# A change to a kernel

A Trainium2 kernel in raw Bass. Each change is traced through the code before it is run; then its result is given, and at the end why.

## The inputs

From the reference program:

~~~python
kernel_name = 'mk_cond_resid_d1_seqx_r4_1c5ae6'
~~~

The reference program's inputs, by name, type and shape:

~~~text
x: float32 [128, 64, 256]
cond_1024: float32 [128, 256]
L0_cond_w_q: float32 [256, 256]
L0_cond_b_q: float32 [256]
L0_cond_w_k: float32 [256, 256]
L0_cond_b_k: float32 [256]
L0_cond_w_v: float32 [256, 256]
L0_cond_b_v: float32 [256]
L0_cond_w_o: float32 [256, 256]
L0_cond_b_o: float32 [256]
L0_cond_w_f1: float32 [256, 1024]
L0_cond_b_f1: float32 [1024]
L0_cond_w_f2: float32 [1024, 256]
L0_cond_b_f2: float32 [256]
L0_cond_w_ada: float32 [256, 1536]
L0_cond_b_ada: float32 [1536]
~~~

## The kernel

This version passes the check below. Parts that the changes do not touch are left out, as marked.

~~~python
import math
from contextlib import ExitStack
import numpy as np
import concourse.bass as bass
from concourse import mybir
F32 = mybir.dt.float32
BF16 = mybir.dt.bfloat16
F16 = mybir.dt.float16
ALU = mybir.AluOpType
ACT = mybir.ActivationFunctionType
AX = mybir.AxisListType
P = 128
EPS = 1e-7
EPS2 = 1e-14
LN_TINY = 1e-18
LN_EPS = 1e-6
MAX_ARG = float(np.float32(1.0 - 1e-5))
AM = 0.5 * math.log((1 + MAX_ARG) / (1 - MAX_ARG))
QK_UP = 64.0
SERIES_BELOW = 0.25
def _beta(a, b):
    return math.exp(math.lgamma(a) + math.lgamma(b) - math.lgamma(a + b))
def after(eng, sem, count):
    if isinstance(count, int) and count <= 0:
        return
    eng.wait_ge(sem, count)
def build(nc, x, cond, w_q, b_q, w_k, b_k, w_v, b_v, w_o, b_o, w_f1, b_f1, w_f2, b_f2, w_ada, b_ada, out):
    B, S, D = x.shape
    FF = w_f1.shape[1]
    H = 16
    HD = D // H
    C = D // P
    FC = FF // P
    TB = P // S
    T = B // TB
    HALF = T // 2
    RATIO = _beta(HD / 2, 0.5) / _beta(D / 2, 0.5)
    G = H // 2
    VW = HD + 1
    NF = 3 * H + 3
    SCALE = 1.0 / math.sqrt(HD)
    assert TB == 2 and C == 2 and H == 16 and HD == 16
    with ExitStack() as ctx:
        def sb(name, shape, dt=F32):
            return ctx.enter_context(nc.sbuf_tensor(name, shape, dt))
        def ps(name, shape):
            return ctx.enter_context(nc.psum_tensor(name, shape, F32))
        def sem(name):
            return ctx.enter_context(nc.semaphore(name))
        mod_dram = nc.dram_tensor("mod_rows", (B, 6 * D), F32).ap()
# ... lines 51 to 53 left out
        at = [0]
        def scratch(n):
            at[0] += n
            return flat[:, at[0] - n:at[0]]
# ... lines 58 to 80 left out
        arrays = sb("arrays", [P, 26, T])
        stats = sb("stats", [P, T, 4])
        mod = sb("mod", [P, 2, 2 * D])
        gate = sb("gate", [P, 2, D])
        lnx = sb("lnx", [P, D])
        t = sb("t", [P, D])
        tT = sb("tT", [P, 2, C, P])
        u = sb("u", [P, 2, 3 * D])
        usq = sb("usq", [P, 3 * D])
        ss_t = sb("ss_t", [P, 2])
        rt = sb("rt", [P, 2])
        ct = sb("ct", [P, 2])
        hs = sb("hs", [P, NF])
        lnh = sb("lnh", [P, NF])
        y0 = sb("y0", [P, NF])
        nw = sb("nw", [P, 4, NF])
        roots = sb("roots", [P, NF])
        rlim = sb("rlim", [P, 3])
        fac = sb("fac", [P, 3 * H])
        qk = sb("qk", [P, 2 * D])
        qk4 = sb("qk4", [P, 2, H, 4, HD], F16)
        v = sb("v", [P, 2, H, TB, VW])
        qkT = sb("qkT", [P, 2, G, P], F16)
        pT = sb("pT", [P, 2, G, S])
        rden = sb("rden", [S, H, TB])
        o = sb("o", [S, TB, H, HD])
        oT = sb("oT", [P, C, P])
        z = sb("z", [P, D])
        st = sb("st", [P, 4])
        junk = sb("junk", [P, 4, D], BF16)
        c_fac = sb("c_fac", [P, NF])
        c_lim = sb("c_lim", [P, 3])
        c_three = sb("c_three", [P, NF])
        c_mhalf = sb("c_mhalf", [P, 2])
        c_half = sb("c_half", [P, 2])
        c_one = sb("c_one", [P, 2])
        c_two = sb("c_two", [P, 2])
        c_eps2 = sb("c_eps2", [P, 2])
        c_tiny = sb("c_tiny", [P, 1])
# ... lines 120 to 131 left out
        rh = sb("rh", [P, 2])
        rf = sb("rf", [P, 2])
        cf = sb("cf", [P, 2])
        parts = sb("parts", [P, 3, 2])
        den = sb("den", [P, 3, 2])
        qf = sb("qf", [P, 2])
        hh = sb("hh", [P, 3, 2])
        ch = sb("ch", [P, 2])
        ca = sb("ca", [P, 2])
        fst = sb("fst", [P, 3, 2])
        fin = sb("fin", [P, 11, 2])
        na = sb("na", [P, 2])
        th = sb("th", [P, 2])
        al2 = sb("al2", [P, 2])
        be2 = sb("be2", [P, 2])
        junk2 = wqkv[:, :, :].rearrange("p c n -> p (c n)")[:, 0:4 * D].bitcast(BF16).rearrange(
            "p (a j d) -> p a j d", a=4, j=2)
        p_t = ps("p_t", [P, 512])
        p_o = ps("p_o", [P, 1024])
        p_oz = ps("p_oz", [P, 512])
        p_qkv = ps("p_qkv", [P, 1024])
        p_s = ps("p_s", [P, 1024])
        s_bank = [p_s[:, 0:512], p_s[:, 512:1024], p_o[:, 0:512], p_o[:, 512:1024]]
        p_qkT = p_s[:, :].bitcast(F16).rearrange("p (a g n) -> p a g n", a=2, g=G)
        cond_in = sem("cond_in"); wada_in = sem("wada_in"); bada_in = sem("bada_in")
        w1_in = sem("w1_in"); w2_in = sem("w2_in"); b1_in = sem("b1_in")
        wqkv_in = sem("wqkv_in"); rows_in = sem("rows_in")
        x_in = [sem(f"x_in{k}") for k in range(8)]
        ident_made = sem("ident_made"); ident16_made = sem("ident16_made"); consts_made = sem("consts_made")
        condT_psum = sem("condT_psum"); condT_made = sem("condT_made")
        ada_psum = sem("ada_psum"); ada_made = sem("ada_made"); ada_plus = sem("ada_plus")
        ada_stored = sem("ada_stored")
        w1T_psum = sem("w1T_psum"); w1T_made = sem("w1T_made"); b1rep_made = sem("b1rep_made")
        ffw_psum = sem("ffw_psum"); ffw_made = sem("ffw_made")
        zeros_set = sem("zeros_set")
        bn_done = sem("bn_done")
        vec_step = sem("vec_step"); vec_asks = sem("vec_asks"); act_answers = sem("act_answers")
        mod_in = [sem(f"mod_in{k}") for k in range(2)]
        gate_in = [sem(f"gate_in{k}") for k in range(2)]
        ln_half = sem("ln_half"); t_ready = sem("t_ready"); t_squared = sem("t_squared")
        rt_ready = sem("rt_ready"); ln_rows = sem("ln_rows"); ct_ready = sem("ct_ready")
        tT_psum = sem("tT_psum"); tT_ready = sem("tT_ready")
        qkv_psum = sem("qkv_psum"); u_ready = sem("u_ready"); u_squared = sem("u_squared")
        heads_summed = sem("heads_summed"); rows_summed = sem("rows_summed"); roots_ready = sem("roots_ready"); rlim_ready = sem("rlim_ready")
        ln_taken = sem("ln_taken"); y0_ready = sem("y0_ready"); newton = sem("newton"); fac_ready = sem("fac_ready")
        qk_ready = sem("qk_ready"); high_ready = sem("high_ready"); low_ready = sem("low_ready"); again_ready = sem("again_ready"); v_ready = sem("v_ready")
        qkT_psum = sem("qkT_psum"); qkT_ready = sem("qkT_ready")
        s_psum = sem("s_psum"); p_ready = sem("p_ready")
        o_psum = sem("o_psum"); rden_ready = sem("rden_ready"); o_ready = sem("o_ready")
        oT_psum = sem("oT_psum"); oT_ready = sem("oT_ready")
        z_psum = sem("z_psum"); z_ready = sem("z_ready"); zg_ready = sem("zg_ready")
        xg_summed = sem("xg_summed"); z_squared = sem("z_squared"); zg_squared = sem("zg_squared")
        stats_kept = sem("stats_kept")
        factors_made = sem("factors_made")
        mod2_in = [sem(f"mod2_in{k}") for k in range(2)]
        gate2_in = [sem(f"gate2_in{k}") for k in range(2)]
        xa_ready = sem("xa_ready"); x1_ready = sem("x1_ready"); ln2_half = sem("ln2_half")
        t2_ready = sem("t2_ready"); t2_squared = sem("t2_squared"); rt2_ready = sem("rt2_ready"); rh_ready = sem("rh_ready"); rf_ready = sem("rf_ready"); cf_ready = sem("cf_ready"); parts_ready = sem("parts_ready"); den_step = sem("den_step")
        ct2_ready = sem("ct2_ready"); t2T_psum = sem("t2T_psum"); t2T_ready = sem("t2T_ready")
        ff_psum = sem("ff_psum"); qf_ready = sem("qf_ready"); hh_half = sem("hh_half"); hh_scaled = sem("hh_scaled"); hh_ready = sem("hh_ready")
        ch_ready = sem("ch_ready"); ca_ready = sem("ca_ready")
        f1_ready = sem("f1_ready"); ff_ready = sem("ff_ready"); fg_ready = sem("fg_ready")
        ff_squared = sem("ff_squared"); fg_squared = sem("fg_squared"); xf_summed = sem("xf_summed")
        fin_step = sem("fin_step"); na_ready = sem("na_ready"); th_ready = sem("th_ready")
# ... lines 196 to 199 left out
        def row(k):
            return arrays[:, k, :]
        x_t = x.rearrange("(t b) s d -> (b s) t d", b=TB)
        out_t = out.rearrange("(t b) s d -> (b s) t d", b=TB)
        def bcast(vec, n):
            return vec.rearrange("(a n) -> a n", a=1).broadcast_to([P, n])
        def mod_rows(i, lo, hi, b):
            return mod_dram[bass.ds(TB * i + b, 1), lo:hi].broadcast_to([S, hi - lo])
        L_A, L_B, L_C, L_D, L_E, L_H, L_L = 0, 1, 2, 3, 4, 5, 6
        FIRST = 8
        M_A, M_B, M_C = 0, 1, 2
        FIRST2 = 4
        FIN_STEPS = 11
        def run_slots(eng, slot, first, items, slots):
            for s in range(first):
                slot(s // 2, s % 2)
            with eng.Fori(first // 2, items // 2) as h:
                slot(h, 0)
                slot(h, 1)
            for s in range(items, slots):
                slot(s // 2, s % 2)
        def count(n):
            return min(n, T) if isinstance(n, int) else n
        def run_tiles(eng, slot):
            run_slots(eng, slot, FIRST, T, T + L_L)
        def run_pairs(eng, slot):
            run_slots(eng, slot, FIRST2, HALF, HALF + M_C)
        def on(h, off, lag, items=T):
            return not isinstance(h, int) or 0 <= 2 * h + off - lag < items
        def on2(h, off, lag):
            return on(h, off, lag, HALF)
        block = ctx.enter_context(nc.Block())
        @block.sync
        def _(sp):
            sp.dma_start(condr, cond[:, :]).then_inc(cond_in, 16)
            sp.dma_start(wada, w_ada.rearrange("(c p) n -> p c n", p=P)).then_inc(wada_in, 16)
            sp.dma_start(bada, bcast(b_ada, 6 * D)).then_inc(bada_in, 16)
            for k in range(8):
                n = T // 8
                sp.dma_start(x_all[:, n * k:n * k + n, :], x_t[:, n * k:n * k + n, :]).then_inc(x_in[k], 16)
            sp.wait_ge(ada_plus, 2)
            sp.dma_start(mod_dram[:, :], ada).then_inc(ada_stored, 16)
            sp.wait_ge(ada_stored, 16)
            def slot(h, off):
                if on(h, off, L_A):
                    i, k = 2 * h + off, off % 2
                    after(sp, t_ready, i - 1)
                    for b in range(TB):
                        sp.dma_start(mod[S * b:S * b + S, k, 0:2 * D], mod_rows(i, 0, 2 * D, b)).then_inc(mod_in[k], 16)
                if on(h, off, L_H):
                    i, k = 2 * h + off - L_H, (off - L_H) % 2
                    after(sp, zg_ready, i - 1)
                    for b in range(TB):
                        sp.dma_start(gate[S * b:S * b + S, k, :], mod_rows(i, 2 * D, 3 * D, b)).then_inc(gate_in[k], 16)
            run_tiles(sp, slot)
            def slot2(h, off):
                if on2(h, off, M_A):
                    i = 2 * h + off - M_A
                    after(sp, t2_ready, 2 * i)
                    for j in range(2):
                        for b in range(TB):
                            sp.dma_start(mod[S * b:S * b + S, j, :], mod_rows(2 * i + j, 3 * D, 5 * D, b)).then_inc(mod2_in[j], 16)
                if on2(h, off, M_B):
                    i = 2 * h + off - M_B
                    after(sp, fg_ready, 2 * i)
                    for j in range(2):
                        for b in range(TB):
                            sp.dma_start(gate[S * b:S * b + S, j, :], mod_rows(2 * i + j, 5 * D, 6 * D, b)).then_inc(gate2_in[j], 16)
                if on2(h, off, M_C):
                    i = 2 * h + off - M_C
                    sp.wait_ge(out_ready, 2 * i + 2)
                    sp.dma_start(out_t[:, bass.ds(2 * i, 2), :], x_all[:, bass.ds(2 * i, 2), :]).then_inc(out_stored, 16)
            sp.wait_ge(t_ready, T)
            sp.wait_ge(zg_ready, T)
            run_pairs(sp, slot2)
            sp.wait_ge(out_stored, 16 * HALF)
        @block.gpsimd
        def _(pool):
# ... lines 278 to 300 left out
            pool.dma_start(b2[:, :], bcast(b_f2, D)).then_inc(rows_in, 16)
            def token_root(i, k):
                pool.wait_ge(t_squared, i + 1)
                after(pool, ct_ready, i - 1)
                pool.tensor_tensor(rt[:, k:k + 1], ss_t[:, k:k + 1], c_mhalf[:, 0:1], ALU.pow).then_inc(rt_ready, 1)
            def head_roots(i):
                pool.wait_ge(y0_ready, i + 1)
                pool.wait_ge(rows_summed, i + 1)
                after(pool, roots_ready, i)
                pool.tensor_tensor(nw[:, 0, :], y0[:, :], y0[:, :], ALU.mult).then_inc(newton, 1)
                pool.wait_ge(newton, 4 * i + 1)
                pool.tensor_tensor(nw[:, 1, :], nw[:, 0, :], hs[:, :], ALU.mult).then_inc(newton, 1)
                pool.wait_ge(newton, 4 * i + 2)
                pool.tensor_tensor(nw[:, 2, :], nw[:, 1, :], c_three[:, :], ALU.subtract).then_inc(newton, 1)
                pool.wait_ge(newton, 4 * i + 3)
                pool.tensor_tensor(nw[:, 3, :], nw[:, 2, :], y0[:, :], ALU.mult).then_inc(newton, 1)
                pool.wait_ge(newton, 4 * i + 4)
                after(pool, fac_ready, i)
                pool.tensor_tensor(roots[:, :], nw[:, 3, :], c_fac[:, :], ALU.mult).then_inc(roots_ready, 1)
            def low_parts(i):
                pool.wait_ge(high_ready, i + 1)
                pool.wait_ge(qk_ready, 2 * i + 2)
                after(pool, qkT_psum, i)
                low = bass.AP(qk4[:, :, :, :, :].tensor, 2 * HD, [[8 * H * HD, P], [4 * H * HD - HD, 2], [4 * HD, H], [1, HD]])
                pool.tensor_tensor(low, qk[:, :].rearrange("p (a h d) -> p a h d", a=2, d=HD), qk4[:, :, :, 0, :],
                                   ALU.subtract).then_inc(low_ready, 1)
            def keep_stats(i):
                pool.wait_ge(z_squared, i + 1)
                pool.wait_ge(zg_squared, i + 1)
                pool.wait_ge(xg_summed, i + 1)
                pool.tensor_copy(stats[:, bass.ds(i, 1), :].rearrange("p a n -> p (a n)"), st[:, :]).then_inc(stats_kept, 1)
            def slot(h, off):
                if on(h, off, L_E):
                    low_parts(2 * h + off - L_E)
                if on(h, off, L_C):
                    token_root(2 * h + off - L_C, (off - L_C) % 2)
                if on(h, off, L_D):
                    head_roots(2 * h + off - L_D)
                if on(h, off, L_L):
                    keep_stats(2 * h + off - L_L)
            run_tiles(pool, slot)
            def token_roots2(i, k):
                pool.wait_ge(t2_squared, 2 * i + 2)
                after(pool, ct2_ready, i)
                pool.tensor_tensor(rt2[:, :], ss2[:, :], c_mhalf[:, :], ALU.pow).then_inc(rt2_ready, 1)
            def inner_roots(i):
                pool.wait_ge(hh_ready, i + 1)
                after(pool, ch_ready, i)
                pool.tensor_tensor(rh[:, :], hh[:, 1, :], c_mhalf[:, :], ALU.pow).then_inc(rh_ready, 1)
            def output_factors(i):
                step = [FIN_STEPS * i]
                def op(k, a, b, f):
                    pool.tensor_tensor(fin[:, k, :], a, b, f).then_inc(fin_step, 1)
                    step[0] = step[0] + 1
                    pool.wait_ge(fin_step, step[0])
                    return fin[:, k, :]
# ... lines 357 to 380 left out
            def add_x(i, j):
                n = 2 * i + j
                pool.wait_ge(yo_ready, n + 1)
                xt = x_all[:, bass.ds(n, 1), :].rearrange("p a d -> p (a d)")
                pool.tensor_tensor(xt, xt, yo[:, j, :], ALU.add).then_inc(out_ready, 1)
# ... lines 386 to 398 left out
        def _(act):
# ... lines 400 to 409 left out
            def rsq():
                asked[0] += 1
                act.wait_ge(vec_asks, asked[0])
                act.activation(row(W1_), row(W0), ACT.Ln).then_inc(ln_rows, 1)
                rsqs[0] += 1
                act.wait_ge(ln_rows, rsqs[0])
                act.activation(row(W2_), row(W1_), ACT.Exp, scale=-0.5).then_inc(act_answers, 1)
            def elementwise(f, src, dst):
                asked[0] += 1
                act.wait_ge(vec_asks, asked[0])
                act.activation(row(dst), row(src), f).then_inc(act_answers, 1)
# ... lines 421 to 426 left out
            def high_parts(i):
                act.wait_ge(qk_ready, 2 * i + 2)
                after(act, qkT_psum, i)
                after(act, low_ready, i)
                after(act, again_ready, 2 * i)
                act.activation(qk4[:, :, :, 0, :], qk[:, :].rearrange("p (a h d) -> p a h d", a=2, d=HD), ACT.Copy).then_inc(high_ready, 1)
            def evac_qkT(i):
                act.wait_ge(qkT_psum, i + 1)
                after(act, s_psum, i)
                act.activation(qkT[:, :, :, :].rearrange("p a g n -> p (a g n)"), p_s[:, :].bitcast(F16), ACT.Copy).then_inc(qkT_ready, 1)
            def evac_oT(i):
                act.wait_ge(oT_psum, i + 1)
                after(act, z_psum, i)
                act.activation(oT[:, :, :].rearrange("p c n -> p (c n)"), p_oz[:, 0:D], ACT.Copy).then_inc(oT_ready, 1)
            def evac_tT(i, k):
                act.wait_ge(tT_psum, i + 1)
                after(act, qkv_psum, i - 1)
                act.activation(tT[:, k, :, :].rearrange("p c n -> p (c n)"), p_t[:, 0:D], ACT.Copy).then_inc(tT_ready, 1)
            def square_u(i, k):
                act.wait_ge(u_ready, i + 1)
                after(act, heads_summed, i)
                act.activation(usq[:, :], u[:, k, :], ACT.Square).then_inc(u_squared, 1)
            def square_t(i, k):
                act.wait_ge(t_ready, i + 1)
                after(act, rt_ready, i - 1)
                after(act, t_squared, i)
                act.activation(junk[:, 0, :], t[:, :], ACT.Square, accum_out=ss_t[:, k:k + 1]).then_inc(t_squared, 1)
            def inverse_norms(i):
                act.wait_ge(rows_summed, i + 1)
                after(act, y0_ready, i)
                act.activation(lnh[:, :], hs[:, :], ACT.Ln, bias=c_tiny[:, 0:1]).then_inc(ln_taken, 1)
                act.wait_ge(ln_taken, i + 1)
                after(act, roots_ready, i)
                act.activation(y0[:, :], lnh[:, :], ACT.Exp, scale=-0.5).then_inc(y0_ready, 1)
            def square_z(i):
                act.wait_ge(z_ready, i + 1)
# ... lines 463 to 469 left out
            def exp_scores(i):
                act.wait_ge(s_psum, i + 1)
                after(act, o_psum, i)
                act.activation(pT[:, :, :, :].rearrange("p e g n -> p (e g n)"), p_s[:, :],
                               ACT.Exp, scale=SCALE / (QK_UP * QK_UP)).then_inc(p_ready, 1)
            def slot(h, off):
                if on(h, off, L_H):
                    evac_qkT(2 * h + off - L_H)
                if on(h, off, L_B):
                    evac_tT(2 * h + off - L_B, (off - L_B) % 2)
                if on(h, off, L_D):
                    square_u(2 * h + off - L_D, (off - L_D) % 2)
                if on(h, off, L_L):
                    evac_oT(2 * h + off - L_L)
                if on(h, off, L_E):
                    high_parts(2 * h + off - L_E)
                if on(h, off, L_H):
                    exp_scores(2 * h + off - L_H)
                if on(h, off, L_D):
                    inverse_norms(2 * h + off - L_D)
                if on(h, off, L_A):
                    square_t(2 * h + off - L_A, (off - L_A) % 2)
                if on(h, off, L_L):
                    square_z(2 * h + off - L_L)
            run_tiles(act, slot)
            rsq()
# ... lines 496 to 501 left out
            def scale_x(i, j):
                n = 2 * i + j
                after(act, x1_ready, n - 1)
                act.activation(xa[:, j, :], x_all[:, bass.ds(n, 1), :].rearrange("p a d -> p (a d)"), ACT.Copy,
                               scale=arrays[:, ALPHA, bass.ds(n, 1)]).then_inc(xa_ready, 1)
            def square_t2(i, j, k):
                n = 2 * i + j
                act.wait_ge(t2_ready, n + 1)
                after(act, rt2_ready, i)
                after(act, t2_squared, n - 1)
                act.activation(junk2[:, 0, j, :], t2[:, k, j, :], ACT.Square, accum_out=ss2[:, j:j + 1]).then_inc(t2_squared, 1)
            def evac_t2T(i, k):
                act.wait_ge(t2T_psum, i + 1)
                after(act, ff_psum, 2 * (i - 1))
                act.activation(t2T[:, k, :, :, :].rearrange("p j c n -> p (j c n)"), p_t[:, :], ACT.Copy).then_inc(t2T_ready, 1)
            def square_ff(i, j):
                n = 2 * i + j
                act.wait_ge(ff_ready, n + 1)
                after(act, parts_ready, 3 * i)
                after(act, ff_squared, n - 1)
                act.activation(junk2[:, 1, j, :], ff[:, j, :], ACT.Square, accum_out=fst[:, 0, j:j + 1]).then_inc(ff_squared, 1)
            def square_fg(i, j):
                n = 2 * i + j
                act.wait_ge(fg_ready, n + 1)
                after(act, fg_squared, n - 1)
                act.activation(junk2[:, 2, j, :], fg[:, j, :], ACT.Square, accum_out=fst[:, 1, j:j + 1]).then_inc(fg_squared, 1)
            def tanh_norm(i):
                act.wait_ge(na_ready, i + 1)
                after(act, parts_ready, 3 * i)
                act.activation(th[:, :], na[:, :], ACT.Tanh).then_inc(th_ready, 1)
            def scale_x1(i, j):
                n = 2 * i + j
                act.wait_ge(al2_ready, i + 1)
                after(act, yo_ready, n - 1)
                act.activation(xo[:, j, :], g_all[:, bass.ds(n, 1), :].rearrange("p a d -> p (a d)"), ACT.Copy,
                               scale=al2[:, j:j + 1]).then_inc(xo_ready, 1)
# ... lines 538 to 559 left out
        def _(pe):
# ... lines 561 to 583 left out
            def inner_sum(dst, lhs, rhs):
                for fc in range(FC):
                    mm = pe.matmul(dst, lhs(fc), rhs(fc), start=fc == 0, stop=fc == FC - 1)
                return mm
# ... lines 588 to 599 left out
            def transpose_t(i):
                pe.wait_ge(t_ready, i + 1)
                after(pe, tT_ready, i)
                for c in range(C):
                    mm = pe.transpose(p_t[:, c * P:c * P + P], t[:, c * P:c * P + P], ident[:, :])
                mm.then_inc(tT_psum, 1)
# ... lines 606 to 613 left out
            def output_waits(i):
                pe.wait_ge(o_ready, 2 * i + 2)
                after(pe, z_ready, i)
            def transpose_o(i):
                for c in range(C):
                    for b in range(TB):
                        mm = pe.transpose(p_oz[:, c * P + b * S:c * P + b * S + S],
                                          o[:, b, c * G:c * G + G, :].rearrange("p h d -> p (h d)"), ident[0:S, 0:S])
                mm.then_inc(oT_psum, 1)
            def project_o(i):
                pe.wait_ge(oT_ready, i + 1)
                for c in range(C):
                    mm = pe.matmul(p_oz[:, 0:D], oT[:, c, :], wo[:, c, :], start=c == 0, stop=c == C - 1)
                mm.then_inc(z_psum, 1)
            def scores_wait(i):
                pe.wait_ge(qkT_ready, i + 1)
            def scores(i):
                for g in range(G):
                    for e in range(2):
                        rows = slice(64 * e, 64 * e + 64)
                        for b in range(TB):
                            tok = slice(S * b, S * b + S)
                            col = 512 * e + S * g
                            mm = pe.matmul(p_s[tok, col:col + S], qkT[rows, 1, g, tok], qkT[rows, 0, g, tok], start=True, stop=True,
                                           skip_group_check=True)
                mm.then_inc(s_psum, 1)
            def qkv(i, k, a):
                if a == 0:
                    pe.wait_ge(tT_ready, i + 1)
                    after(pe, u_ready, i)
                for c in range(C):
                    mm = pe.matmul(p_qkv[:, a * D:a * D + D], tT[:, k, c, :], wqkv[:, c, a * D:a * D + D], start=c == 0, stop=c == C - 1)
                return mm
            def attend(i, k):
                pe.wait_ge(p_ready, i + 1)
                pe.wait_ge(v_ready, 2 * i + 2)
                after(pe, o_ready, 2 * i)
                for n in range(H):
                    col = 512 * (n // G) + n % G * TB * VW
                    mm = pe.matmul(p_o[0:S, col:col + TB * VW], pT[:, n % 2, n // 2, :],
                                   v[:, k, n, :, :].rearrange("p b n -> p (b n)"), start=True, stop=True)
                mm.then_inc(o_psum, 1)
            def slot(h, off):
                if on(h, off, L_H):
                    transpose_qk(2 * h + off - L_H)
                if on(h, off, L_B):
                    transpose_t(2 * h + off - L_B)
                if on(h, off, L_C):
                    i, k = 2 * h + off - L_C, (off - L_C) % 2
                    qkv(i, k, 0)
                if on(h, off, L_L):
                    output_waits(2 * h + off - L_L)
                if on(h, off, L_C):
                    qkv(i, k, 1)
                if on(h, off, L_L):
                    transpose_o(2 * h + off - L_L)
                if on(h, off, L_H):
                    scores_wait(2 * h + off - L_H)
                if on(h, off, L_C):
                    qkv(i, k, 2).then_inc(qkv_psum, 1)
                if on(h, off, L_H):
                    scores(2 * h + off - L_H)
                if on(h, off, L_L):
                    project_o(2 * h + off - L_L)
                if on(h, off, L_H):
                    attend(2 * h + off - L_H, (off - L_H) % 2)
            run_tiles(pe, slot)
            def transpose_t2(i, k):
                pe.wait_ge(t2_ready, 2 * i + 2)
                after(pe, t2T_ready, i)
                for m in range(4):
                    mm = pe.transpose(p_t[:, m * P:m * P + P], t2[:, k, m // 2, (m % 2) * P:(m % 2) * P + P], ident[:, :])
                mm.then_inc(t2T_psum, 1)
# ... lines 687 to 689 left out
                after(pe, hh_ready, i - 1)
                bank = (p_qkv, p_s)[k]
                for c in range(C):
                    pe.matmul(bank[:, 512 * j:512 * j + 512], t2T[:, k, j, c, :], wff[:, c, :], start=c == 0, stop=c == C - 1)
                for c in range(C):
                    mm = pe.matmul(s_bank[2 + k][:, j:j + 1], t2T[:, k, j, c, :], w1b[:, c:c + 1], start=c == 0, stop=c == C - 1)
                mm.then_inc(ff_psum, 1)
            def slot2(h, off):
                if on2(h, off, M_A):
                    i, k = 2 * h + off - M_A, (off - M_A) % 2
                    transpose_t2(i, k)
                    for j in range(2):
                        inner(i, j, k)
            pe.wait_ge(factors_made, 1)
            run_pairs(pe, slot2)
        @block.vector
        def _(dve):
            dve.wait_ge(ident_made, 2)
            dve.tensor_copy(ident16[:, :], ident[:, :]).then_inc(ident16_made, 1)
            dve.wait_ge(condT_psum, 1)
            dve.tensor_copy(condT.rearrange("p c n -> p (c n)"), p_t[:, 0:D]).then_inc(condT_made, 1)
            dve.tensor_copy(b1col, p_t[:, D:D + FC]).then_inc(b1rep_made, 1)
            dve.wait_ge(b1rep_made, 1)
            dve.tensor_copy(b1rep, b1col.unsqueeze(2).broadcast_to([P, FC, P])).then_inc(b1rep_made, 1)
            dve.wait_ge(ada_psum, 1)
            dve.wait_ge(bada_in, 16)
            for n, bank in enumerate((p_qkv[:, 0:512], p_qkv[:, 512:1024], p_oz[:, :])):
                dve.tensor_tensor(ada[:, n * 512:n * 512 + 512], bank, bada[:, n * 512:n * 512 + 512], ALU.add).then_inc(ada_made, 1)
            dve.wait_ge(ada_made, 3)
            for n in (1, 4):
                dve.tensor_scalar(ada[:, n * D:n * D + D], ada[:, n * D:n * D + D], 1.0, None, ALU.add).then_inc(ada_plus, 1)
            n = T // 8
            for k in range(8):
                dve.wait_ge(x_in[k], 16)
                with dve.Fori(n * k, n * k + n) as i:
                    dve.bn_stats(bn[:, bass.ds(i, 1), :].rearrange("p a n -> p (a n)"),
                                 x_all[:, bass.ds(i, 1), :].rearrange("p a d -> p (a d)")).then_inc(bn_done, 1)
            dve.wait_ge(ffw_psum, 1)
            for m in range(C):
# ... lines 729 to 734 left out
            def step(ins):
                ins.then_inc(vec_step, 1)
                steps[0] += 1
                dve.wait_ge(vec_step, steps[0])
            def tt(dst, a, b, f):
                step(dve.tensor_tensor(row(dst), row(a), row(b), f))
            def ts(dst, a, s1, f1_, s2=None, f2_=None):
                if f2_ is None:
                    step(dve.tensor_scalar(row(dst), row(a), s1, None, f1_))
                else:
                    step(dve.tensor_scalar(row(dst), row(a), s1, s2, f1_, f2_))
            def stt(dst, a, s1, b, f1_, f2_):
                step(dve.scalar_tensor_tensor(out=row(dst), in0=row(a), scalar=s1, in1=row(b), op0=f1_, op1=f2_))
            def ask():
                dve.drain().then_inc(vec_asks, 1)
                asks[0] += 1
                dve.wait_ge(act_answers, asks[0])
            def rsq(dst):
                ask()
                tt(W3, W2_, W2_, ALU.mult)
                stt(W3, W3, -0.5, W0, ALU.mult, ALU.mult)
                stt(dst, W3, 1.5, W2_, ALU.add, ALU.mult)
            def log_map_factor(dst, xx):
# ... lines 758 to 761 left out
                ts(W6, W5, -1.0, ALU.mult, 1.0, ALU.add)
                step(dve.reciprocal(row(W6), row(W6)))
                stt(W7, W5, 1.0, W6, ALU.add, ALU.mult)
                ask()
# ... lines 766 to 777 left out
            def norm_factor(dst, s, var):
                tt(W0, s, s, ALU.mult)
                tt(W0, W0, var, ALU.mult)
                ts(W0, W0, LN_EPS, ALU.add)
                rsq(W4)
                tt(dst, s, W4, ALU.mult)
            dve.wait_ge(bn_done, T)
            part = lambda k: bn[:, :, k]
            add = lambda dst, a, b, f: step(dve.tensor_tensor(row(dst), a, b, f))
            add(MEAN, part(1), part(4), ALU.add)
            ts(MEAN, MEAN, 0.5, ALU.mult)
            add(W0, part(1), part(4), ALU.subtract)
            add(W1_, part(2), part(5), ALU.add)
            tt(W0, W0, W0, ALU.mult)
            stt(W0, W0, D / 4.0, W1_, ALU.mult, ALU.add)
            ts(VAR, W0, 1.0 / D, ALU.mult)
            tt(W1_, MEAN, MEAN, ALU.mult)
            stt(XX, W1_, float(D), W0, ALU.mult, ALU.add)
            ts(OMX, XX, -1.0, ALU.mult, 1.0, ALU.add)
            log_map_factor(W12, XX)
            norm_factor(R1, W12, VAR)
            dve.wait_ge(wqkv_in, 96)
            dve.wait_ge(rows_in, 48)
            dve.wait_ge(zeros_set, 4)
            dve.wait_ge(ada_stored, 16)
            def tile_of(big, i):
                return big[:, bass.ds(i, 1), :].rearrange("p a d -> p (a d)")
            def modulate(i, k, half):
                dve.wait_ge(mod_in[k], 32 * half + 32)
                after(dve, t_ready, i)
                dve.scalar_tensor_tensor(out=lnx[:, :], in0=tile_of(x_all, i), scalar=arrays[:, MEAN, bass.ds(i, 1)],
                                         in1=mod[:, k, D:2 * D], op0=ALU.subtract, op1=ALU.mult).then_inc(ln_half, 1)
                dve.wait_ge(ln_half, i + 1)
                after(dve, tT_psum, i)
                after(dve, t_squared, i)
                dve.scalar_tensor_tensor(out=t[:, :], in0=lnx[:, :], scalar=arrays[:, R1, bass.ds(i, 1)],
                                         in1=mod[:, k, 0:D], op0=ALU.mult, op1=ALU.add).then_inc(t_ready, 1)
            def project(i, k):
                dve.wait_ge(rt_ready, i + 1)
                after(dve, u_ready, i - 1)
                dve.tensor_scalar(ct[:, k:k + 1], rt[:, k:k + 1], AM, 1.0, ALU.mult, ALU.min).then_inc(ct_ready, 1)
                dve.wait_ge(qkv_psum, i + 1)
                dve.wait_ge(ct_ready, i + 1)
                after(dve, qk_ready, 2 * i - 2)
                after(dve, v_ready, 2 * i - 2)
                after(dve, u_squared, i - 1)
                dve.scalar_tensor_tensor(out=u[:, k, :], in0=p_qkv[:, 0:3 * D], scalar=ct[:, k:k + 1],
                                         in1=bqkv[:, :], op0=ALU.mult, op1=ALU.add).then_inc(u_ready, 1)
            def sum_squares(i):
                dve.wait_ge(u_squared, i + 1)
                after(dve, roots_ready, i)
                dve.tensor_reduce(hs[:, 0:3 * H], usq[:, :].rearrange("p (a d) -> p a d", d=HD), AX.X, ALU.add).then_inc(heads_summed, 1)
                dve.wait_ge(heads_summed, i + 1)
                dve.tensor_reduce(hs[:, 3 * H:NF], hs[:, 0:3 * H].rearrange("p (a h) -> p a h", h=H), AX.X, ALU.add).then_inc(rows_summed, 1)
            def normalise(i):
                dve.wait_ge(o_psum, i + 1)
                after(dve, o_ready, 2 * i)
                oh = p_o[0:S, :].rearrange("p (c n) -> p c n", c=2)[:, :, 0:G * TB * VW].rearrange(
                    "p c (g b n) -> p c g b n", b=TB, n=VW)
                for c in range(2):
                    dve.reciprocal(rden[:, c * G:c * G + G, :], oh[:, c, :, :, HD]).then_inc(rden_ready, 1)
                dve.wait_ge(rden_ready, 2 * i + 2)
                after(dve, oT_psum, i)
                for b in range(TB):
                    dve.tensor_tensor(o[:, b, :, :].rearrange("p (c g) d -> p c g d", c=2), oh[:, :, :, b, 0:HD],
                                      rden[:, :, b].rearrange("p (c g) -> p c g", c=2).unsqueeze(3).broadcast_to([S, 2, G, HD]),
                                      ALU.mult).then_inc(o_ready, 1)
            def gate_z(i, k, half):
                dve.wait_ge(z_psum, i + 1)
                after(dve, z_squared, i)
                after(dve, zg_ready, i)
                dve.tensor_tensor(z[:, :], p_oz[:, 0:D], bo[:, :], ALU.add).then_inc(z_ready, 1)
                dve.wait_ge(z_ready, i + 1)
                dve.wait_ge(gate_in[k], 32 * half + 32)
                after(dve, stats_kept, i)
                dve.scalar_tensor_tensor(out=tile_of(g_all, i), in0=z[:, :], scalar=1.0, in1=gate[:, k, :],
                                         op0=ALU.mult, op1=ALU.mult, accum_out=st[:, 1:2]).then_inc(zg_ready, 1)
                dve.wait_ge(zg_ready, i + 1)
                after(dve, xg_summed, i)
                dve.scalar_tensor_tensor(out=junk[:, 3, :], in0=tile_of(x_all, i), scalar=1.0, in1=tile_of(g_all, i),
                                         op0=ALU.mult, op1=ALU.mult, accum_out=st[:, 2:3]).then_inc(xg_summed, 1)
            def scale_qk(i, k):
                dve.wait_ge(roots_ready, i + 1)
                after(dve, fac_ready, i)
                dve.tensor_tensor(rlim[:, :], roots[:, 3 * H:NF], c_lim[:, :], ALU.min).then_inc(rlim_ready, 1)
                dve.wait_ge(rlim_ready, i + 1)
                after(dve, qk_ready, 2 * i)
                after(dve, v_ready, 2 * i)
                dve.tensor_tensor(fac[:, :].rearrange("p (a h) -> p a h", a=3),
                                  roots[:, 0:3 * H].rearrange("p (a h) -> p a h", a=3),
                                  rlim[:, :].unsqueeze(2).broadcast_to([P, 3, H]), ALU.min).then_inc(fac_ready, 1)
                dve.wait_ge(fac_ready, i + 1)
                after(dve, low_ready, i)
                for a in range(2):
                    part = slice(a * D, a * D + D)
                    dve.tensor_tensor(qk[:, part].rearrange("p (h d) -> p h d", d=HD), u[:, k, part].rearrange("p (h d) -> p h d", d=HD),
                                      fac[:, a * H:a * H + H].unsqueeze(2).broadcast_to([P, H, HD]), ALU.mult).then_inc(qk_ready, 1)
            def scale_v(i, k):
                after(dve, o_psum, i - 1)
                for b in range(TB):
                    own = slice(S * b, S * b + S)
                    dve.tensor_tensor(v[own, k, :, b, 0:HD], u[own, k, 2 * D:3 * D].rearrange("p (h d) -> p h d", d=HD),
                                      fac[own, 2 * H:3 * H].unsqueeze(2).broadcast_to([S, H, HD]), ALU.mult).then_inc(v_ready, 1)
            def repeat_parts(i):
                dve.wait_ge(high_ready, i + 1)
                dve.wait_ge(low_ready, i + 1)
                after(dve, qkT_psum, i)
                q4, k4 = (qk4[:, a, :, :, :].rearrange("p h (y z) d -> p h y z d", y=2) for a in range(2))
                dve.tensor_copy(q4[:, :, :, 1, :], q4[:, :, :, 0, :]).then_inc(again_ready, 1)
                dve.tensor_copy(k4[:, :, 1, :, :], k4[:, :, 0, :, :]).then_inc(again_ready, 1)
            def slot(h, off):
                if on(h, off, L_D):
                    project(2 * h + off - L_D, (off - L_D) % 2)
                if on(h, off, L_L):
                    normalise(2 * h + off - L_L)
                if on(h, off, L_E):
                    scale_qk(2 * h + off - L_E, (off - L_E) % 2)
                if on(h, off, L_D):
                    sum_squares(2 * h + off - L_D)
                if on(h, off, L_A):
                    modulate(2 * h + off - L_A, (off - L_A) % 2, h + (off - L_A) // 2)
                if on(h, off, L_E):
                    scale_v(2 * h + off - L_E, (off - L_E) % 2)
                    repeat_parts(2 * h + off - L_E)
                if on(h, off, L_L):
                    gate_z(2 * h + off - L_L, (off - L_L) % 2, h + (off - L_L) // 2)
            run_tiles(dve, slot)
            dve.wait_ge(stats_kept, T)
            sm = lambda k: stats[:, :, k]
            step(dve.tensor_scalar(row(W0), sm(0), EPS2, None, ALU.max))
            rsq(W4)
            ts(W4, W4, AM, ALU.mult, 1.0, ALU.min)
            tt(W5, W4, W4, ALU.mult)
            add(W0, row(W5), sm(3), ALU.mult)
            ts(W0, W0, EPS2, ALU.max)
            rsq(W6)
            tt(W7, W0, W6, ALU.mult)
            ask()
            tt(W8, W8, W6, ALU.mult)
            tt(W9, W8, W4, ALU.mult)
            tt(W10, W9, W9, ALU.mult)
            add(W10, row(W10), sm(3), ALU.mult)
            add(W11, row(W9), sm(2), ALU.mult)
            ts(W11, W11, 2.0, ALU.mult, 1.0, ALU.add)
            tt(W12, XX, W10, ALU.mult)
            tt(W12, W12, W11, ALU.add)
            ts(W12, W12, EPS, ALU.max)
            step(dve.reciprocal(row(W12), row(W12)))
            tt(W13, W11, W10, ALU.add)
            tt(ALPHA, W13, W12, ALU.mult)
# ... lines 928 to 956 left out
            def first_sum(i, j):
                n = 2 * i + j
                dve.wait_ge(xa_ready, n + 1)
                g = tile_of(g_all, n)
                dve.scalar_tensor_tensor(out=g, in0=g, scalar=arrays[:, BETA, bass.ds(n, 1)], in1=xa[:, j, :],
                                         op0=ALU.mult, op1=ALU.add).then_inc(x1_ready, 1)
# ... lines 963 to 1027 left out
            def output_clip(i):
                dve.wait_ge(rf_ready, i + 1)
                after(dve, parts_ready, 3 * i)
                dve.tensor_scalar(cf[:, :], rf[:, :], AM, 1.0, ALU.mult, ALU.min).then_inc(cf_ready, 1)
            def sum_factors(i):
# ... lines 1033 to 1039 left out
                dve.wait_ge(den_step, 3 * i + 2)
                dve.reciprocal(den[:, 2, :], den[:, 1, :]).then_inc(den_step, 1)
                dve.wait_ge(den_step, 3 * i + 3)
                after(dve, xo_ready, 2 * i)
# ... lines 1044 to 1073 left out
_WEIGHTS = ["w_q", "b_q", "w_k", "b_k", "w_v", "b_v", "w_o", "b_o", "w_f1", "b_f1", "w_f2", "b_f2", "w_ada", "b_ada"]
_INS = ["x", "cond_1024"] + ["L0_cond_" + n for n in _WEIGHTS]
def kernel(**inputs):
# ... lines 1077 to 1080 left out
    for name in _INS:
        a = np.ascontiguousarray(inputs[name])
        arrays[f"in_{name}"] = a
        args.append(nc.dram_tensor(f"in_{name}", a.shape, mybir.dt.from_np(a.dtype), kind="ExternalInput").ap())
    out = nc.dram_tensor("out", inputs["x"].shape, F32, kind="ExternalOutput").ap()
# ... lines 1086 to 1089 left out
~~~

## The check

Each version is built for the chip and then run in the instruction-level simulator with its race detector on. The run must end, and the outputs must be finite and agree with the reference within bounds. A version can fail by a data race, a semaphore race, a deadlock, NaN or inf, wrong values, a read of memory that it has not written, or a refusal by the build. The simulator fills memory that was never written with NaN and refuses most reads of bytes that still belong to an earlier tile. The race detector takes semaphore waits and drains, with what follows from them, as order. Queue order serves between TensorE's matmuls and transposes, except in the row-tile case below; on another engine it does not order a compute instruction's write after an earlier compute instruction's read, whatever the distance. It also counts as data races, when nothing orders them, two engines on one PSUM bank and 32-partition quadrant, reads included; two matmuls from different row tiles of one tiling mode into one bank and quadrant; and two Pool instructions in which different Q7 cores both read or both write the same 16 partitions, the cores being counted from each operand's start partition. A wait on an engine's compute instruction covers its earlier compute instructions. Most reads of SBUF or PSUM bytes last written under another tensor's name are refused, padding included.

## Change 1, to the kernel above

~~~diff
--- before.py
+++ after.py
@@ -148,6 +148,8 @@
             "p (a j d) -> p a j d", a=4, j=2)
         p_t = ps("p_t", [P, 512])
         p_o = ps("p_o", [P, 1024])
+        p_oh = p_o[0:S, :].rearrange("p (c n) -> p c n", c=2)[:, :, 0:G * TB * VW].rearrange(
+            "p c (g b n) -> p c g b n", b=TB, n=VW)
         p_oz = ps("p_oz", [P, 512])
         p_qkv = ps("p_qkv", [P, 1024])
         p_s = ps("p_s", [P, 1024])
@@ -317,6 +319,13 @@
                 pool.wait_ge(newton, 4 * i + 4)
                 after(pool, fac_ready, i)
                 pool.tensor_tensor(roots[:, :], nw[:, 3, :], c_fac[:, :], ALU.mult).then_inc(roots_ready, 1)
+            def scale_v(i, k):
+                pool.wait_ge(fac_ready, i + 1)
+                after(pool, o_psum, i - 1)
+                for b in range(TB):
+                    own = slice(S * b, S * b + S)
+                    pool.tensor_tensor(v[own, k, :, b, 0:HD], u[own, k, 2 * D:3 * D].rearrange("p (h d) -> p h d", d=HD),
+                                      fac[own, 2 * H:3 * H].unsqueeze(2).broadcast_to([S, H, HD]), ALU.mult).then_inc(v_ready, 1)
             def low_parts(i):
                 pool.wait_ge(high_ready, i + 1)
                 pool.wait_ge(qk_ready, 2 * i + 2)
@@ -331,6 +340,7 @@
                 pool.tensor_copy(stats[:, bass.ds(i, 1), :].rearrange("p a n -> p (a n)"), st[:, :]).then_inc(stats_kept, 1)
             def slot(h, off):
                 if on(h, off, L_E):
+                    scale_v(2 * h + off - L_E, (off - L_E) % 2)
                     low_parts(2 * h + off - L_E)
                 if on(h, off, L_C):
                     token_root(2 * h + off - L_C, (off - L_C) % 2)
@@ -807,15 +817,17 @@
                 after(dve, t_ready, i)
                 dve.scalar_tensor_tensor(out=lnx[:, :], in0=tile_of(x_all, i), scalar=arrays[:, MEAN, bass.ds(i, 1)],
                                          in1=mod[:, k, D:2 * D], op0=ALU.subtract, op1=ALU.mult).then_inc(ln_half, 1)
+            def shift_t(i, k):
                 dve.wait_ge(ln_half, i + 1)
                 after(dve, tT_psum, i)
                 after(dve, t_squared, i)
                 dve.scalar_tensor_tensor(out=t[:, :], in0=lnx[:, :], scalar=arrays[:, R1, bass.ds(i, 1)],
                                          in1=mod[:, k, 0:D], op0=ALU.mult, op1=ALU.add).then_inc(t_ready, 1)
-            def project(i, k):
+            def clip_t(i, k):
                 dve.wait_ge(rt_ready, i + 1)
                 after(dve, u_ready, i - 1)
                 dve.tensor_scalar(ct[:, k:k + 1], rt[:, k:k + 1], AM, 1.0, ALU.mult, ALU.min).then_inc(ct_ready, 1)
+            def project(i, k):
                 dve.wait_ge(qkv_psum, i + 1)
                 dve.wait_ge(ct_ready, i + 1)
                 after(dve, qk_ready, 2 * i - 2)
@@ -827,57 +839,55 @@
                 dve.wait_ge(u_squared, i + 1)
                 after(dve, roots_ready, i)
                 dve.tensor_reduce(hs[:, 0:3 * H], usq[:, :].rearrange("p (a d) -> p a d", d=HD), AX.X, ALU.add).then_inc(heads_summed, 1)
+            def sum_rows(i):
                 dve.wait_ge(heads_summed, i + 1)
                 dve.tensor_reduce(hs[:, 3 * H:NF], hs[:, 0:3 * H].rearrange("p (a h) -> p a h", h=H), AX.X, ALU.add).then_inc(rows_summed, 1)
-            def normalise(i):
+            def softmax_sums(i):
                 dve.wait_ge(o_psum, i + 1)
                 after(dve, o_ready, 2 * i)
-                oh = p_o[0:S, :].rearrange("p (c n) -> p c n", c=2)[:, :, 0:G * TB * VW].rearrange(
-                    "p c (g b n) -> p c g b n", b=TB, n=VW)
                 for c in range(2):
-                    dve.reciprocal(rden[:, c * G:c * G + G, :], oh[:, c, :, :, HD]).then_inc(rden_ready, 1)
+                    dve.reciprocal(rden[:, c * G:c * G + G, :], p_oh[:, c, :, :, HD]).then_inc(rden_ready, 1)
+            def normalise(i):
                 dve.wait_ge(rden_ready, 2 * i + 2)
                 after(dve, oT_psum, i)
                 for b in range(TB):
-                    dve.tensor_tensor(o[:, b, :, :].rearrange("p (c g) d -> p c g d", c=2), oh[:, :, :, b, 0:HD],
+                    dve.tensor_tensor(o[:, b, :, :].rearrange("p (c g) d -> p c g d", c=2), p_oh[:, :, :, b, 0:HD],
                                       rden[:, :, b].rearrange("p (c g) -> p c g", c=2).unsqueeze(3).broadcast_to([S, 2, G, HD]),
                                       ALU.mult).then_inc(o_ready, 1)
-            def gate_z(i, k, half):
+            def add_bo(i):
                 dve.wait_ge(z_psum, i + 1)
                 after(dve, z_squared, i)
                 after(dve, zg_ready, i)
                 dve.tensor_tensor(z[:, :], p_oz[:, 0:D], bo[:, :], ALU.add).then_inc(z_ready, 1)
+            def gate_z(i, k, half):
                 dve.wait_ge(z_ready, i + 1)
                 dve.wait_ge(gate_in[k], 32 * half + 32)
                 after(dve, stats_kept, i)
                 dve.scalar_tensor_tensor(out=tile_of(g_all, i), in0=z[:, :], scalar=1.0, in1=gate[:, k, :],
                                          op0=ALU.mult, op1=ALU.mult, accum_out=st[:, 1:2]).then_inc(zg_ready, 1)
+            def dot_x(i):
                 dve.wait_ge(zg_ready, i + 1)
                 after(dve, xg_summed, i)
                 dve.scalar_tensor_tensor(out=junk[:, 3, :], in0=tile_of(x_all, i), scalar=1.0, in1=tile_of(g_all, i),
                                          op0=ALU.mult, op1=ALU.mult, accum_out=st[:, 2:3]).then_inc(xg_summed, 1)
-            def scale_qk(i, k):
+            def limit(i):
                 dve.wait_ge(roots_ready, i + 1)
                 after(dve, fac_ready, i)
                 dve.tensor_tensor(rlim[:, :], roots[:, 3 * H:NF], c_lim[:, :], ALU.min).then_inc(rlim_ready, 1)
+            def factors(i):
                 dve.wait_ge(rlim_ready, i + 1)
                 after(dve, qk_ready, 2 * i)
                 after(dve, v_ready, 2 * i)
                 dve.tensor_tensor(fac[:, :].rearrange("p (a h) -> p a h", a=3),
                                   roots[:, 0:3 * H].rearrange("p (a h) -> p a h", a=3),
                                   rlim[:, :].unsqueeze(2).broadcast_to([P, 3, H]), ALU.min).then_inc(fac_ready, 1)
+            def scale_qk(i, k):
                 dve.wait_ge(fac_ready, i + 1)
                 after(dve, low_ready, i)
                 for a in range(2):
                     part = slice(a * D, a * D + D)
                     dve.tensor_tensor(qk[:, part].rearrange("p (h d) -> p h d", d=HD), u[:, k, part].rearrange("p (h d) -> p h d", d=HD),
                                       fac[:, a * H:a * H + H].unsqueeze(2).broadcast_to([P, H, HD]), ALU.mult).then_inc(qk_ready, 1)
-            def scale_v(i, k):
-                after(dve, o_psum, i - 1)
-                for b in range(TB):
-                    own = slice(S * b, S * b + S)
-                    dve.tensor_tensor(v[own, k, :, b, 0:HD], u[own, k, 2 * D:3 * D].rearrange("p (h d) -> p h d", d=HD),
-                                      fac[own, 2 * H:3 * H].unsqueeze(2).broadcast_to([S, H, HD]), ALU.mult).then_inc(v_ready, 1)
             def repeat_parts(i):
                 dve.wait_ge(high_ready, i + 1)
                 dve.wait_ge(low_ready, i + 1)
@@ -888,19 +898,34 @@
             def slot(h, off):
                 if on(h, off, L_D):
                     project(2 * h + off - L_D, (off - L_D) % 2)
+                if on(h, off, L_E):
+                    limit(2 * h + off - L_E)
+                if on(h, off, L_L):
+                    softmax_sums(2 * h + off - L_L)
+                if on(h, off, L_E):
+                    factors(2 * h + off - L_E)
                 if on(h, off, L_L):
                     normalise(2 * h + off - L_L)
                 if on(h, off, L_E):
                     scale_qk(2 * h + off - L_E, (off - L_E) % 2)
+                if on(h, off, L_A):
+                    modulate(2 * h + off - L_A, (off - L_A) % 2, h + (off - L_A) // 2)
                 if on(h, off, L_D):
                     sum_squares(2 * h + off - L_D)
                 if on(h, off, L_A):
-                    modulate(2 * h + off - L_A, (off - L_A) % 2, h + (off - L_A) // 2)
+                    shift_t(2 * h + off - L_A, (off - L_A) % 2)
+                if on(h, off, L_D):
+                    sum_rows(2 * h + off - L_D)
+                if on(h, off, L_L):
+                    add_bo(2 * h + off - L_L)
                 if on(h, off, L_E):
-                    scale_v(2 * h + off - L_E, (off - L_E) % 2)
                     repeat_parts(2 * h + off - L_E)
                 if on(h, off, L_L):
                     gate_z(2 * h + off - L_L, (off - L_L) % 2, h + (off - L_L) // 2)
+                if on(h, off, L_C):
+                    clip_t(2 * h + off - L_C, (off - L_C) % 2)
+                if on(h, off, L_L):
+                    dot_x(2 * h + off - L_L)
             run_tiles(dve, slot)
             dve.wait_ge(stats_kept, T)
             sm = lambda k: stats[:, :, k]
~~~

### Trace

1. The hunks, in order.
- `p_oh`: the view of `p_o[0:S, :]` formerly called `oh`, hoisted; same tensor, same PSUM banks.
- Pool gains `scale_v`: reads `u[own, k, 2D:3D]` and `fac[own, 2H:3H]`, writes `v`, waits on `fac_ready` and `o_psum`, increments `v_ready` twice.
- The Pool slot calls `scale_v` before `low_parts` at lag 4.
- DVE functions are cut at their waits: `shift_t`, `clip_t`, `sum_rows`, `softmax_sums`, `add_bo`, `dot_x`, `limit`, `factors`. DVE's `scale_v` and its `o_psum` wait leave.
- The DVE slot is reordered; `clip_t` moves from lag 3 to lag 2.

Partly left out and not guessed at: `transpose_qk`, `square_z`, the Pool set-up that fills `v`.

2. Orders in slot s, with S = 64, D = 256.
- DVE: project(s-3), limit(s-4), softmax_sums(s-6), factors(s-4), normalise(s-6), scale_qk(s-4), modulate(s), sum_squares(s-3), shift_t(s), sum_rows(s-3), add_bo(s-6), repeat_parts(s-4), gate_z(s-6), clip_t(s-2), dot_x(s-6).
- Pool: scale_v(s-4), low_parts(s-4), token_root(s-2), head_roots(s-3), keep_stats(s-6).
- ACT: evac_qkT(s-5), evac_tT(s-1), square_u(s-3), evac_oT(s-6), high_parts(s-4), exp_scores(s-5), inverse_norms(s-3), square_t(s), square_z(s-6).
- PE: transpose_qk(s-5), transpose_t(s-1), qkv(s-2) parts 0 and 1, transpose_o(s-6), qkv(s-2) part 2, scores(s-5), project_o(s-6), attend(s-5).

3. Is Pool's `scale_v` legal? `u`, `fac` and `v` are `sb` tensors, so no PSUM operand appears. All three are fp32 and start at the same partition, 0 for b = 0 and 64 for b = 1. `v[own, k, :, b, 0:HD]` is [64, 16, 16], and the other two operands match that shape. Two free dimensions and a multiply are within a `tensor_tensor`.

4. The Q7 rule of the check: cores are counted from each operand's start partition. For b = 0, cores 0–3 serve partitions 0–63. For b = 1 the start is 64, so partitions 64–79 count as core 0 and 112–127 as core 3. The two calls of one tile touch disjoint partitions and cannot clash with each other. A clash needs another Pool instruction on the same bytes with another start.
- `u`: among the printed Pool instructions only `scale_v` reads it.
- `fac`: `head_roots` waits on `fac_ready` but reads `c_fac`, a different tensor. `low_parts` reads `qk` and `qk4`.
- `v`: scale_v(i) and scale_v(i+2) use the same start for the same b, so the same cores.
- The neighbouring full-width instructions (`low_parts`, `keep_stats`) do use cores 4–7 on partitions 64–127, but on other tensors. The rule, read as a data race, concerns shared memory.
- A full-width fill of `v` in the set-up would be such a pair. DVE runs `dve.wait_ge(zeros_set, 4)` before its tile loop. factors(0) follows that wait, and scale_v(0) waits `fac_ready >= 1`. Whatever `zeros_set` counts is thus complete before scale_v(0). Which instructions it counts is in the omitted lines, and that is the open point.

The Trainium skill, "GPSIMD Engine Reference", warns that consecutive Pool instructions are no barrier between cores. No printed Pool instruction reads `v`, so that warning finds no pair.

5. Inputs of scale_v(i). `fac` is written by factors(i), which increments `fac_ready` to i+1; the wait is `pool.wait_ge(fac_ready, i + 1)`. `u[:, k]` is written by project(i) in DVE slot i+3, earlier than factors(i) in slot i+4, and a wait on an engine's compute instruction covers its earlier compute instructions. For i = 0: project(0) in slot 3, factors(0) in slot 4, wait for 1. Can `fac_ready` run ahead? factors(i+1) waits `v_ready >= 2i+2`, which only scale_v(i) supplies.

6. Overwrites of what scale_v(i) reads. factors(i+1) has `after(dve, v_ready, 2 * i)`, which evaluates to 2i+2. project(i+2) rewrites the same half k with `after(dve, v_ready, 2 * i - 2)`, which evaluates to 2i+2. For i = 3: project(5) in slot 8 waits for 8, reached by scale_v(3) in Pool slot 7. Both reads are covered.

7. Writes of `v`. The earlier reader of half k is attend(i-2), which raises `o_psum` to i-1; `after(pool, o_psum, i - 1)` matches. It runs in PE slot i+3, one slot before Pool's slot i+4. For i = 0 and 1 the count is at most 0 and is skipped. attend(i) waits `v_ready >= 2i+2`. All increments now come from Pool, two per tile, with 2T after the last tile T-1.

8. `clip_t` at lag 2. clip_t(i) in slot i+2 waits `rt_ready >= i+1` from token_root(i), Pool slot i+2. project(i) in slot i+3 waits `ct_ready >= i+1`. The write of `ct[:, k]` follows the read by project(i-2) through `after(dve, u_ready, i - 1)`. token_root(i+2) rewrites `rt[:, k]` after `ct_ready >= i+1`, which is clip_t(i). On the first trips: clip_t(0) in slot 2, project(0) in slot 3. On the last: the loop's final slot is T-1, giving clip_t(T-3); the tail slots T and T+1 give T-2 and T-1, and `on` stops it there. k = (off-2) % 2 = i % 2, and project's (off-3) % 2 is i % 2 as well.

9. Is there a cycle within slot s?
- project(s-3) needs qkv and `ct` from slot s-1. limit(s-4) needs head_roots(s-4) from Pool slot s-1. softmax_sums(s-6) needs attend from slot s-1.
- factors(s-4) needs `v_ready` from slot s-1; it releases Pool's scale_v(s-4).
- normalise(s-6) releases transpose_o(s-6), which releases evac_oT(s-6). ACT's earlier items need project(s-3), transpose_qk(s-5) and transpose_t(s-1), all available.
- high_parts(s-4) needs scale_qk(s-4), which DVE reaches without ACT's slot s. low_parts follows.
- sum_squares(s-3) needs square_u(s-3). shift_t(s) needs `tT_psum >= s` and `t_squared >= s`, the latter from slot s-1.
- add_bo(s-6) needs project_o, behind scores(s-5), which needs only evac_qkT.
- repeat_parts needs high and low, both done. clip_t(s-2) needs token_root(s-2), which follows low_parts and needs only older counts.
- head_roots(s-3) needs sum_rows and inverse_norms. The latter sits behind exp_scores(s-5), which needs scores.
- keep_stats(s-6) needs dot_x, last on DVE, and DVE waits on nothing behind it in slot s. gate_z waits `stats_kept >= s-6` from slot s-1.
- `transpose_qk` presumably consumes repeat_parts of slot s-1, which still lies in that slot; its waits are unseen.

Every wait resolves backwards.

10. The split DVE functions keep each wait beside its instruction.
- `lnx`: modulate(i) has `after(dve, t_ready, i)` against shift_t(i-1).
- `rlim`: `after(dve, fac_ready, i)`.
- `hs` tail in sum_rows(i): head_roots(i-1) is covered by `roots_ready >= i` in sum_squares; inverse_norms(i-1) precedes it through `y0_ready`.
- `st[:, 2:3]` in dot_x(i): `stats_kept >= i` was waited earlier, in gate_z.
- The removed `o_psum >= i-1` wait, s-5 in slot s, equals softmax_sums' wait earlier in that slot.

11. PSUM neighbours. add_bo(i) reads `p_oz` after `z_psum`, which follows evac_oT through `oT_ready`. transpose_o(i+1) waits `z_ready >= i+1`. `p_o` reads end before attend by `after(pe, o_ready, 2 * i)`. `p_qkv` is guarded by `after(pe, u_ready, i)`. No bank gets two engines at once.

12. Forecast. No printed pair is unordered and no cycle forms. The riskiest new access is Pool's write of `v[64:128]` under shifted core numbering. It is closed by `pool.wait_ge(fac_ready, i + 1)`, which carries `zeros_set`, and by `after(pool, o_psum, i - 1)`. The version is expected to pass, with a Q7-core data race as the remaining risk.

Verdict before the run: it passes the check (chance of passing: 77 in 100).

### Result

The version failed with a data race.

~~~text
RaceCondition: Serialization hazard (Pool instruction with Q7 core 0 reading SBUF partitions 64-79 then Pool instruction with Q7 core 4 reading SBUF partitions 64-79): the earlier instruction is Pool instruction #36 and engine Pool is only synchronized with Pool instructions through #34 when the current instruction issues; two Q7 cores both reading, or both writing, the same 16 SBUF partitions at the same time can corrupt data and hang the Pool engine (seen on trn2 hardware). Make the Pool engine wait for the earlier instruction's completion before it issues the current one.
Earlier instruction:
I-483 :  PL TensorTensor out=[dt.float32@v_set+69649:[[1088, 64], [34, 16], [1, 16]]] in=[dt.float32@u_set+98816:[[1536, 64], [1, 256]], dt.float32@fac_set+3104:[[48, 64], [1, 16], [0, 16]]] op=AluOpType.mult  update:S[v_ready]++1
Current instruction:
I-486 :  PL TensorTensor wait:S[qk_ready]>=2 out=[dt.float16@qk4_set+32:[[2048, 128], [1008, 2], [64, 16], [1, 16]]] in=[dt.float32@qk_set:[[512, 128], [1, 512]], dt.float16@qk4_set:[[2048, 128], [64, 32], [1, 16]]] op=AluOpType.subtract  update:S[low_ready]++1
~~~

## Trying a fix

The message's earlier instruction is `scale_v(0)` with b = 1: v offset 69649 is 64 * 1088 + 17, so its Q7 core 0 reads partitions 64-79. The current one, `low_parts(0)`, starts at partition 0, so core 4 reads them. Its waits on `high_ready` and `qk_ready` do not cover #36. The added slot call put the two together; step 4 wrongly exempted different tensors, but the hazard concerns partitions. A repair that keeps the shifted multiply beside its full-width Pool neighbours must order both edges of the shifted multiply. After it, `low_parts` needs `v_ready` at 2i+2. Before it, `fac_ready` covers `head_roots(i)` but not the later `keep_stats(i - 3)`, since `factors(i)` precedes `gate_z(i - 2)`; `stats_kept` at i-2 closes that. One full-width multiply is no alternative, because b also shifts the free offset in `v`.

~~~diff
--- before.py
+++ after.py
@@ -323,4 +323,5 @@
                 pool.wait_ge(fac_ready, i + 1)
                 after(pool, o_psum, i - 1)
+                after(pool, stats_kept, i - 2)
                 for b in range(TB):
                     own = slice(S * b, S * b + S)
@@ -328,4 +329,5 @@
                                       fac[own, 2 * H:3 * H].unsqueeze(2).broadcast_to([S, H, HD]), ALU.mult).then_inc(v_ready, 1)
             def low_parts(i):
+                pool.wait_ge(v_ready, 2 * i + 2)
                 pool.wait_ge(high_ready, i + 1)
                 pool.wait_ge(qk_ready, 2 * i + 2)
~~~

Both waits name Pool increments already issued: in slot s, `keep_stats` has supplied s-6, which is i-2, and `scale_v(i)` has supplied 2i+2. Neither can deadlock, and later Pool work inherits the order. The two multiplies of one tile touch disjoint partitions. For i up to 2 no `keep_stats` precedes, and `fac_ready` covers `head_roots`. The remaining risk is a hidden second fault in the reordered Vector slot or in left-out lines; the printed orders found none. Chance of passing: 88 in 100.

The patched version passed the check.

The run bears out the cause and shows no second fault; the wait on `v_ready` is the one that orders the reported pair. The patched version was not run on a chip. The patch cures the hazard and gives up overlap between `scale_v` and its full-width Pool neighbours. No run tested the `stats_kept` hunk alone. "One full-width multiply is no alternative" is false: writing `v[:, k, :, :, 0:HD]` with factors zeroed for the other b would start every operand at partition 0.

## Why change 1 failed

The deciding rule comes from the check: two Pool instructions may not have different Q7 cores both read, or both write, the same 16 partitions without order between them. It compares partitions, not tensors or bytes. Before the change the sliced multiplies ran on DVE, so Pool had no such pair here. The message says that the hazard can corrupt data and hang Pool, as seen on trn2 hardware; this kernel was not run on a chip.

The trace in hindsight. Step 4 named the right neighbours and dismissed them, reading into the rule a condition on shared memory that the check's wording, "both read or both write the same 16 partitions", does not contain. The printed slot puts `scale_v` directly before `low_parts`, which at tile 0 has no wait on `v_ready`, direct or through `high_ready` and `qk_ready`; that was enough to forecast the race. Step 12 then closed the risk with `fac_ready` and `o_psum`. Those order `scale_v` after whatever `zeros_set` counts and after `attend`'s reads of `v`, but do not order the next Pool instruction after `scale_v`, nor `scale_v` after the preceding `keep_stats`. Its "No printed pair is unordered" was therefore false. The patched version adds both orders.

To carry over. When a partition-sliced instruction moves to Pool, number its Q7 cores from each operand's start partition and compare with the Pool instructions before and after it, whatever tensors they touch. Where different cores of two such instructions both read, or both write, the same 16 partitions, as with a start other than 0 and a full-width instruction over the same partitions, the later one needs a completion wait on the earlier or an explicit drain between them, unless another wait or drain already gives that order. A rewrite that gives both the same start partition also removes the hazard.
